# A change to a kernel

A Trainium2 kernel in raw Bass. Each change is traced through the code before it is run; then its result is given, and at the end why.

## The inputs

The reference program's inputs, by name, type and shape:

~~~text
x: float32 [4, 256, 256]
ctx_2048: float32 [4, 64, 256]
L0_attn_w_qkv: float32 [256, 768]
L0_attn_b_qkv: float32 [768]
L0_attn_w_o: float32 [256, 256]
L0_xattn_ln_w: float32 [256]
L0_xattn_ln_b: float32 [256]
L0_xattn_wq: float32 [2048, 256]
L0_xattn_wq_scale: float32 []
L0_xattn_q_in_scale: float32 [256]
L0_xattn_wqx: float32 [2048, 256]
L0_xattn_wqx_scale: float32 []
L0_xattn_qx_in_scale: float32 [256]
L0_xattn_wk: float32 [1024, 256]
L0_xattn_wk_scale: float32 []
L0_xattn_k_in_scale: float32 [256]
L0_xattn_wv: float32 [1024, 256]
L0_xattn_wv_scale: float32 []
L0_xattn_v_in_scale: float32 [256]
L0_xattn_w_kv_x: float32 [2048, 256]
L0_xattn_qln_w: float32 [128]
L0_xattn_qln_b: float32 [128]
L0_xattn_kln_w: float32 [128]
L0_xattn_kln_b: float32 [128]
L0_xattn_qxln_w: float32 [128]
L0_xattn_qxln_b: float32 [128]
L0_xattn_kxln_w: float32 [128]
L0_xattn_kxln_b: float32 [128]
L0_xattn_wproj: float32 [256, 4096]
L0_xattn_proj_w_scale: float32 []
L0_xattn_proj_in_scale: float32 []
L0_xattn_proj_smooth: float32 [4096]
L0_ffn_w_gate: float32 [256, 64]
L0_ffn_w_shared_up: float32 [256, 128]
L0_ffn_w_shared_down: float32 [64, 256]
L0_ffn_w_up: float32 [64, 256, 64]
L0_ffn_w_down: float32 [64, 32, 256]
L1_attn_Wq: float32 [256, 2048]
L1_attn_bq: float32 [2048]
L1_attn_Wcmp: float32 [256, 1]
L1_attn_bcmp: float32 [1]
L1_attn_Wk: float32 [256, 128]
L1_attn_bk: float32 [128]
L1_attn_Wv: float32 [256, 128]
L1_attn_bv: float32 [128]
L1_attn_Wlk: float32 [256, 2048]
L1_attn_blk: float32 [2048]
L1_attn_Wlv: float32 [256, 2048]
L1_attn_blv: float32 [2048]
L1_attn_qn_w: float32 [128]
L1_attn_kn_w: float32 [128]
L1_attn_Wo: float32 [2048, 256]
L1_attn_bo: float32 [256]
L1_xattn_context_lens: int32 [1]
L1_xattn_Wq: float32 [256, 256]
L1_xattn_bq: float32 [256]
L1_xattn_gq: float32 [256]
L1_xattn_Wk: float32 [256, 256]
L1_xattn_bk: float32 [256]
L1_xattn_gk: float32 [256]
L1_xattn_Wv: float32 [256, 256]
L1_xattn_bv: float32 [256]
L1_xattn_Wk_img: float32 [256, 256]
L1_xattn_bk_img: float32 [256]
L1_xattn_gk_img: float32 [256]
L1_xattn_Wv_img: float32 [256, 256]
L1_xattn_bv_img: float32 [256]
L1_xattn_Wo: float32 [256, 256]
L1_xattn_bo: float32 [256]
L1_ffn_W_router: float32 [8, 256]
L1_ffn_W_sgate: float32 [1, 256]
L1_ffn_Ws_gate_up: float32 [256, 1408]
L1_ffn_Ws_down: float32 [704, 256]
L1_ffn_We_gate_up: float32 [8, 256, 352]
L1_ffn_We_down: float32 [8, 176, 256]
~~~

## The kernel

This version passes the check below. Parts that the changes do not touch are left out, as marked.

~~~python
from contextlib import ExitStack
import concourse.bass as bass
from concourse import mybir
F32 = mybir.dt.float32
BF16 = mybir.dt.bfloat16
U16 = mybir.dt.uint16
ALU = mybir.AluOpType
ACT = mybir.ActivationFunctionType
AX_X = mybir.AxisListType.X
P = 128
B = 4
S = 256
H = 256
NT = S // P
HC = H // P
SC = 64
# ... lines 17 to 23 left out
N_SIDE = 8448
FE_AT = 0
AT_D = 6656
# ... lines 27 to 29 left out
    def f32(self, *shape):
        n = 1
        for d in shape:
            n *= d
        ap = self.arena[:, self.at:self.at + n]
        self.at += n
        assert self.at <= self.end, (self.at, self.end)
        if len(shape) == 1:
            return ap
        names = "abcd"[:len(shape)]
        return ap.rearrange(f"p ({' '.join(names)}) -> p {' '.join(names)}", **dict(zip(names, shape)))
# ... lines 41 to 51 left out
def rearr(d, k):
    return d.rearrange("(k p) n -> p k n", k=k)
def rows_of(g, turn, tiles):
    return g.x[:, bass.ts(turn, tiles * H)].rearrange("p (t n) -> p t n", t=tiles)
def norm_out(nc, after, ps_y, x, r, st, mv, tiles, var_ready, scale=None):
    if scale is None:
        after(nc.vector.tensor_tensor(r, ps_y, x, ALU.add))
    else:
        after(nc.vector.scalar_tensor_tensor(out=r, in0=ps_y, scalar=scale, in1=x, op0=ALU.mult, op1=ALU.add))
    for t in range(tiles):
        last = nc.vector.bn_stats(st[:, t, :], r[:, t, :])
    after(last)
    for t in range(tiles):
        last = nc.vector.bn_aggr(mv[:, t, :], st[:, t, :])
    after(last)
    nc.vector.tensor_scalar(mv[:, :, 1], mv[:, :, 1], EPS_LN, None, ALU.add).then_inc(var_ready, 1)
def norm_end(nc, g, r, mv, rstd, dst, tiles):
    def each(column):
        return column.unsqueeze(2).to_broadcast([P, tiles, H])
    nc.gpsimd.tensor_tensor(r, r, each(mv[:, :, 0]), ALU.subtract)
    nc.gpsimd.tensor_tensor(rstd, mv[:, :, 1], g.minus_half[:, 0:tiles], ALU.pow)
    nc.gpsimd.drain()
    return nc.gpsimd.tensor_tensor(dst, r, each(rstd), ALU.mult)
def attn0(nc, g, load):
    NH, HD = 16, 16
# ... lines 77 to 95 stand in the diff
        g.a_wqk, g.a_wv, g.a_wo, g.a_bqk, g.a_bv, g.mask_causal, g.ident, g.identb)
    with nc.Block() as block:
        @block.sync
        def _(sp):
            load(sp)
        @block.tensor
        def _(pe):
            pe.wait_ge(g.a_loaded, g.a_loads * 16)
            with pe.Fori(0, B) as b:
                pe.wait_ge(xb_ready, b + 1)
                for c in range(HC):
                    for t in range(NT):
                        last = nc.tensor.transpose(ps[:, 4, c * S + t * P:c * S + (t + 1) * P],
                                                   xb[:, t, c * P:(c + 1) * P], ident)
                last.then_inc(xt_ps, 1)
                pe.wait_ge(xt_ready, b + 1)
                for j in range(4):
                    if j >= 2:
                        pe.wait_ge(qk_ready, b * 4 + j - 1)
                    for half in range(2):
                        for k in range(HC):
                            c = 2 * j + half
                            last = nc.tensor.matmul(ps[:, 4 + j % 2, half * S:(half + 1) * S],
                                                    wqk[:, k, c * P:(c + 1) * P], xT[:, k, :],
                                                    start=k == 0, stop=k == HC - 1)
# ... lines 121 to 130 stand in the diff
                    bank, row, c = h % 2, 32 * (h % 4), h // 4
                    q, kk = qkT[row:row + HD, c, :], qkT[row:row + HD, 4 + c, :]
                    nc.tensor.matmul(ps[:, bank, 0:384], identb, mask, start=True, stop=False)
                    nc.tensor.matmul(ps[:, bank, 0:P], q[:, 0:P], kk[:, 0:P], start=False, stop=False)
# ... lines 135 to 176 stand in the diff
            act.wait_ge(g.a_loaded, g.a_loads * 16)
            with act.Fori(0, B) as b:
                nc.scalar.activation(xb, g.x[:, bass.ts(b, NT * H)].rearrange("p (t n) -> p t n", t=NT),
                                     ACT.Copy).then_inc(xb_ready, 1)
                act.wait_ge(xt_ps, b + 1)
                nc.scalar.activation(xT.rearrange("p c s -> p (c s)"), ps[:, 4, :],
                                     ACT.Copy).then_inc(xt_ready, 1)
                for j in range(4):
                    act.wait_ge(qk_ps, b * 4 + j + 1)
                    for half in range(2):
                        c = 2 * j + half
                        last = nc.scalar.activation(qkT[:, c, :], ps[:, 4 + j % 2, half * S:(half + 1) * S],
# ... lines 189 to 203 stand in the diff
            def after(_):
                nc.vector.drain()
# ... lines 206 to 213 stand in the diff
                    after(nc.vector.tensor_reduce(nmx[:, h, 1:2], ps[:, h % 2, P:384], AX_X, ALU.max,
# ... lines 215 to 242 stand in the diff
            nc.gpsimd.sem_inc(room_free, 1)
            pool.wait_ge(g.b_loaded, g.b_loads * 16)
            for b in range(B):
                if 1 in STAGES:
                    prep_xattn0(nc, g, b)
                    nc.gpsimd.drain().then_inc(g.b_prepared, 1)
                pool.wait_ge(var_ready, b + 1)
                norm_end(nc, g, r, mv, rstd, rows_of(g, b, NT), NT).then_inc(room_free, 1)
# ... lines 251 to 255 left out
HS = HT * P
def ffn(nc, g, pre, layer, load):
    ps, w = g.ps, Carve(g.work)
# ... lines 259 to 265 left out
    xb_ready, xt_ps, xt_ready, lg_ps, lg_exp, mask_ready, pos_ps, wt_in, wt_ps, wt_ready = g.sems(
        " ".join(pre + n for n in "xb xt_ps xt lg lg_exp mask pos wt_in wt_ps wt".split()))
    g_ps, u_ps, sg_ready, h_ready, y_ps, var_ready, room_free, lg_less = g.sems(
        " ".join(pre + n for n in "g u sg h y var room lg_less".split()))
    xb = w.f32(HT, H)
    xT = w.f32(HC, HS)
# ... lines 272 to 288 left out
    ident, tri, ones = g.ident, g.tri, g.onesb
    def banks(b):
        return (6, 6, 7) if b == 0 else (4, 0, 1)
    with nc.Block() as block:
# ... lines 293 to 296 left out
        def _(pe):
# ... lines 298 to 345 left out
            def spread(b, c):
                m = FROWS[c]
                out, cols = ps[0:m, 4 + c % 2, :], slice(c * P, c * P + m)
# ... lines 349 to 352 left out
            def down(b, t):
# ... lines 354 to 360 left out
                if t == HT - 1:
                    last.then_inc(y_ps, 1)
# ... lines 363 to 396 left out
        def _(act):
            def tokens(b):
                if b:
                    act.wait_ge(xt_ps, b)
                nc.scalar.activation(xb, rows_of(g, b, HT), ACT.Copy).then_inc(xb_ready, 1)
            def exps(b):
                if layer == 0:
                    act.wait_ge(lg_ps, b + 1)
                    lg = ps[:, banks(b)[1], 0:HT * NR].rearrange("p (t e) -> p t e", t=HT)
                    nc.scalar.activation(tmp, lg, ACT.Exp, scale=-1.0).then_inc(lg_exp, 1)
                else:
                    act.wait_ge(lg_less, b + 1)
                    nc.scalar.activation(tmp, tmp, ACT.Exp).then_inc(lg_exp, 1)
# ... lines 410 to 425 left out
        def _(dve):
            def after(_):
                nc.vector.drain()
# ... lines 429 to 499 left out
            for b in range(HB):
# ... lines 501 to 516 left out
                dve.wait_ge(y_ps, b + 1)
                dve.wait_ge(room_free, b + 1)
# ... lines 519 to 521 left out
        def _(pool):
            nc.gpsimd.sem_inc(room_free, 1)
            for b in range(HB):
                pool.wait_ge(var_ready, b + 1)
                norm_end(nc, g, r, mv, rstd, rows_of(g, b, HT), HT).then_inc(room_free, 1)
# ... lines 527 to 529 left out
def prep_xattn0(nc, g, part):
    names = (("q",), ("qx",), ("k", "kx"), ("v",))[part]
    for n in names:
# ... lines 533 to 540 left out
        if n != "v":
            for k in range(HC):
                cols = w[:, k, 0:heads * P].rearrange("p (h d) -> p h d", d=P)
                room = g.b_sums[:, 0:heads * P // 2].rearrange("p (h d) -> p h d", h=heads)
                half, src = P // 2, cols
                while half:
# ... lines 547 to 549 left out
                    half, src = half // 2, room
# ... lines 551 to 558 left out
def xattn0(nc, g, load):
    NH, G, HG = 16, 8, 4
    ps, w, w2 = g.ps, Carve(g.work), Carve(g.side, 4224)
    wq, wqx, wk, wv, wkx = (g.b_w[n][0] for n in "q qx k v kx".split())
    ident = g.ident
    start, z_ready, zt_ps, xk_ready, xm_ready, xq_ready, cond_ready, stats_ready, stats_rstd = g.sems(
        "b_start b_z b_zt b_xk b_xm b_xq b_cond b_stats b_stats_rstd")
    pj_ps, sq_ready, ms_ready, rr_ready, qn_ready, tq_ps, qt_ready, v_ps, v_ready = g.sems(
        "b_pj b_sq b_ms b_rr b_qn b_tq b_qt b_v_ps b_v")
    sc_ps, sm_ready, p_ready, pn_ready, pt_ps, pt_ready, o_ps = g.sems(
        "b_sc b_sm b_p b_pn b_pt_ps b_pt b_o")
    yq_ready, ym_ready, cq_ready, cq_used, var_ready, room_free = g.sems("b_yq b_ym b_cq b_cq_used b_var b_room")
# ... lines 571 to 581 left out
    pr = w.f32(2, 512)
    pT = w.f32(2, 512)
# ... lines 584 to 587 left out
    sp = w.f32(2, 512)
# ... lines 589 to 592 left out
    nmx = w.f32(2, 8)
    rs = w.f32(2, 8)
# ... lines 595 to 629 left out
    with nc.Block() as block:
# ... lines 631 to 634 left out
        def _(pe):
            pe.wait_ge(g.b_prepared, 4)
            with pe.Fori(0, B) as b:
# ... lines 638 to 659 left out
                def values_in(j):
                    t, half = j // 2, j % 2
                    if j == 0:
                        pe.wait_ge(xq_ready, b * 3 + 1)
                        pe.wait_ge(v_ready, b * 5 + 1)
# ... lines 665 to 694 left out
                def scores(n):
                    kind, h = tasks[n]
                    if n < 2:
                        pe.wait_ge(v_ready, b * 5 + 2 + n)
# ... lines 699 to 701 left out
                    if n >= 2:
                        pe.wait_ge(p_ready, b * NTASK + n - 1)
# ... lines 704 to 727 left out
                def values(n):
                    kind, h = tasks[n]
                    pe.wait_ge(pt_ready, b * NTASK + n + 1)
                    if n == 0:
                        pe.wait_ge(v_ready, b * 5 + 5)
                    m = next(m for m in range(NPAIR) if pair_end[m] >= n)
                    if m >= 1:
                        pe.wait_ge(yq_ready, b * NPAIR + m)
                    if kind == "c":
                        for k in range(NT):
                            last = nc.tensor.matmul(ps[:, 3, (h % 2) * S:(h % 2 + 1) * S],
                                                    v[:, k, (h // 2) * P:(h // 2 + 1) * P],
                                                    pT[:, n % 2, k * S:(k + 1) * S],
                                                    start=k == 0, stop=k == NT - 1)
                    else:
                        for i in range(2):
                            last = nc.tensor.matmul(ps[:, 3, i * S:(i + 1) * S],
                                                    vx[:, i, (h // 2) * P:(h // 2 + 1) * P],
                                                    pT[:, n % 2, 0:S], start=True, stop=True)
                    last.then_inc(o_ps, 1)
# ... lines 748 to 773 left out
        def _(act):
            act.wait_ge(g.b_prepared, 4)
            act.wait_ge(start, 1)
            with act.Fori(0, B) as b:
# ... lines 778 to 781 left out
                def turned(u):
# ... lines 783 to 794 left out
                    nc.scalar.activation(dst, ps[:, UNIT_BANK[u % 3], :].rearrange("p (h s) -> p h s", h=HG)[:, :, 0:rows],
                                         ACT.Identity, bias=g.b_norm[:, j + 1:j + 2],
                                         scale=g.b_norm[:, j:j + 1]).then_inc(qt_ready, 1)
                def values_out(j):
                    t, half = j // 2, j % 2
# ... lines 800 to 819 left out
                for n in range(NTASK + 2):
                    if n < NTASK:
# ... lines 822 to 825 left out
                        if kind == "c":
                            for t in range(NT):
                                last = nc.scalar.activation(pr[:, n % 2, t * S:(t + 1) * S],
                                                            ps[:, n % 2, t * S:(t + 1) * S], ACT.Exp,
                                                            bias=nmx[:, n % 2, t:t + 1],
                                                            accum_out=rs[:, n % 2, t:t + 1])
# ... lines 832 to 837 left out
                    if n >= 2 and n - 2 in pair_of:
# ... lines 839 to 842 left out
                        for i, c in enumerate(chunks_of(m)):
                            last = nc.scalar.activation(ybf[:, m % 2, i * S:(i + 1) * S],
                                                        ps[:, 3, i * S:(i + 1) * S], ACT.Copy,
                                                        scale=g.b_smooth[:, c:c + 1])
# ... lines 847 to 850 left out
                    if 1 <= n <= NTASK:
# ... lines 852 to 854 left out
                        cols = 512 if tasks[n - 1][0] == "c" else S
# ... lines 856 to 859 left out
            def after(_):
                nc.vector.drain()
# ... lines 862 to 1007 left out
def attn1(nc, g, load):
    NH, HG, NC, RATIO = 16, 4, 64, 4
    ps, w = g.ps, Carve(g.work)
    wq, wlk, wlv, wo, wck, wcv, wcmp = g.d_w
    bq, blk, blv, bck, bcv, bcmp, rope, rope_q, rope_k, rope_c, gain, bo = g.d_v
    ident, identb = g.ident, g.identb
# ... lines 1014 to 1017 left out
    sc_ps, sm_ready, p_ready, pn_ready, xs_ready, xe_ready, xm_ready, xr_ready, xn_ready, o_ps, cx_ready, cx_used = g.sems(
        " ".join("d_" + n for n in "sc sm p pn xs xe xm xr xn o cx cx_used".split()))
    var_ready, xbo_ready = g.sems("d_var d_xbo")
    xb = w.f32(NT, H)
    xT = w.f32(HC, S)
# ... lines 1023 to 1026 left out
    pr = w.f32(2, 384)
    pT = Carve(g.big, 5120, AT_D).f32(4, 384)
# ... lines 1029 to 1041 left out
    nmx, rs = w.f32(2, 2), w.f32(2, 2)
# ... lines 1043 to 1055 left out
    before = [("t", 0), ("u", 0), ("u", 1), ("c", 0), ("u", 2), ("u", 3)]
# ... lines 1057 to 1089 left out
    with nc.Block() as block:
# ... lines 1091 to 1094 left out
        def _(pe):
            def project_at(b, u):
# ... lines 1097 to 1100 left out
                cols = slice(k % 4 * 512, (k % 4 + 1) * 512)
# ... lines 1102 to 1158 left out
            with pe.Fori(0, B) as b:
# ... lines 1160 to 1184 left out
                def values(m):
                    pe.wait_ge(ring_out, NBEFORE + b * NRING + place[("x", m)] + 1)
                    if m == 0:
                        pe.wait_ge(cv_ready, b + 1)
                    if m:
                        pe.wait_ge(cx_ready, b * NPAIR + m)
                    if m % 2 == 0:
                        pe.wait_ge(pj_out, b * NU + 6 * (m // 2) + 6)
                    for i in range(2):
                        h = 2 * m + i
                        out = ps[:, 3, i * S:(i + 1) * S]
                        cols = slice((h % 4) * P, (h % 4 + 1) * P)
                        nc.tensor.matmul(out, cvp[:, i, :], pTs[:, m % 2, :], start=True, stop=False)
                        nc.tensor.matmul(out, v[:, h // 4 % 2, 0, cols], pT[:, h % 4, 0:S], start=False, stop=False)
                        last = nc.tensor.matmul(out[:, P:S], v[:, h // 4 % 2, 1, cols], pT[:, h % 4, S:384],
                                                start=False, stop=True)
                    last.then_inc(o_ps, 1)
# ... lines 1202 to 1234 left out
        def _(act):
# ... lines 1236 to 1243 left out
            def turned_at(b, e, i, n):
# ... lines 1245 to 1251 left out
                elif kind == "u":
# ... lines 1253 to 1256 left out
                    ins = nc.scalar.activation(dst, bank.rearrange("p (h s) -> p h s", h=HG), ACT.Copy,
                                               scale=gain[:, 0:1] if what == "q" else gain[:, 1:2])
# ... lines 1259 to 1287 left out
            with act.Fori(0, B) as b:
# ... lines 1289 to 1292 left out
                for n in range(NSLOT):
# ... lines 1294 to 1298 left out
                    if h is not None:
# ... lines 1300 to 1305 left out
                        nc.scalar.activation(pr[:, h % 2, 0:P], ps[:, h % 2, 0:P], ACT.Exp,
                                             bias=nmx[:, h % 2, 0:1], accum_out=rs[:, h % 2, 0:1])
                        nc.scalar.activation(pr[:, h % 2, P:384], ps[:, h % 2, P:384], ACT.Exp,
                                             bias=nmx[:, h % 2, 1:2], accum_out=rs[:, h % 2, 1:2])
# ... lines 1310 to 1332 left out
        def _(dve):
            def after(_):
                nc.vector.drain()
# ... lines 1336 to 1374 left out
            def entry_logits(s):
                dve.wait_ge(wl_ps, s + 1)
                nc.vector.tensor_scalar(wl, ps[:, PJ_BANK[1], 0:S], bcmp, None, ALU.add).then_inc(wl_in, 1)
# ... lines 1378 to 1391 left out
            def entries_in(s):
                dve.wait_ge(c_ps, s + 1)
                nc.vector.tensor_tensor(cks, ps[:, PJ_BANK[1], 0:P], bck, ALU.add).then_inc(c_in, 1)
                nc.vector.tensor_tensor(cvn, ps[:, PJ_BANK[1], P:2 * P], bcv, ALU.add).then_inc(cv_in, 1)
            def entries_meansq(s):
                dve.wait_ge(csq, s + 1)
                nc.vector.tensor_scalar(css, css, 1.0 / P, EPS_RMS, ALU.mult, ALU.add).then_inc(cms, 1)
# ... lines 1399 to 1415 left out
            with dve.Fori(0, B) as b:
# ... lines 1417 to 1426 left out
                for n in range(NSLOT):
# ... lines 1428 to 1430 left out
                    if h is not None:
                        dve.wait_ge(sc_ps, b * NH + h + 1)
# ... lines 1433 to 1448 left out
                    if 1 <= n <= NTASK and head_of(n - 1) is not None:
                        h = head_of(n - 1)
                        dve.wait_ge(p_ready, b * NH + h + 1)
# ... lines 1452 to 1455 left out
                        nc.vector.tensor_scalar(pr[:, h % 2, P:384], pr[:, h % 2, P:384], rs[:, h % 2, 1:2], None,
                                                ALU.mult).then_inc(pn_ready, 1)
# ... lines 1458 to 1463 left out
                    if n >= 3 and n % 3 == 0 and n // 3 - 1 < NPAIR:
# ... lines 1465 to 1470 left out
                        nc.vector.reciprocal(srs[:, m % 2, :], srs[:, m % 2, :]).then_inc(xr_ready, 1)
# ... lines 1472 to 1484 left out
        def _(pool):
# ... lines 1486 to 1497 left out
            def entries_rotated(s):
                pool.wait_ge(cn, s + 1)
                rotate(nc.gpsimd, cks.unsqueeze(1), rope_c, crot, 1).then_inc(cr, 1)
# ... lines 1501 to 1509 left out
            with pool.Fori(0, B) as b:
# ... lines 1511 to 1514 left out
                def sparse_in(m):
                    pool.wait_ge(p_ready, b * NH + 2 * m + 2)
# ... lines 1517 to 1529 left out
                for n in range(NSLOT):
# ... lines 1531 to 1536 left out
                    if n == E_SLOT:
                        pool.wait_ge(ent_ready, b + 2)
                        nc.gpsimd.tensor_tensor(r, rows_of(g, b, NT), bo.unsqueeze(1).to_broadcast([P, NT, H]),
                                                ALU.add).then_inc(xbo_ready, 1)
# ... lines 1541 to 1546 left out
                pool.wait_ge(var_ready, b + 1)
                norm_end(nc, g, r, mv, rstd, rows_of(g, b, NT), NT)
def xattn1(nc, g, load):
    NH, HD, NQ = 16, 16, 4
    ps, w = g.ps, Carve(g.work)
    wq, wk, wv, wo, condT, condT2, bq, bk, bv, bo, gq, gk = g.e_weights
    ident = g.ident
    xb_ready, xt_ps, xt_ready, q_ps, q_in, ss_ready, ms_ready, rq_ready, qp_ready, qt_ps, qt_ready = g.sems(
        "e_xb e_xt_ps e_xt e_q_ps e_q_in e_ss e_ms e_rq e_qp e_qt_ps e_qt")
    kv_ps, k_in, kss, kms, krq, kp_ready, kt_ps, kt_ready, cleared = g.sems(
        "e_kv_ps e_k_in e_kss e_kms e_krq e_kp e_kt_ps e_kt e_cleared")
    sc_ps, sm_ready, p_ready, pt_ps, pt_ready, o_ps, ctx_ready, ct_ps, ct_ready, y_ps, var_ready, xbo_ready = g.sems(
        "e_sc e_sm e_p e_pt_ps e_pt e_o e_ctx e_ct_ps e_ct e_y e_var e_xbo")
    xb = w.f32(NT, H)
    xT = w.f32(HC, S)
# ... lines 1562 to 1568 left out
    mx, rs = w.f32(NT, NH), w.f32(NT, NH)
    pr = w.f32(NT, NH * SC)
    pT = w.f32(NH * SC)
    ctx = w.f32(NT, H)
    ctxT = w.f32(HC, S)
# ... lines 1574 to 1581 left out
    with nc.Block() as block:
# ... lines 1583 to 1586 left out
        def _(pe):
# ... lines 1588 to 1625 left out
            with pe.Fori(0, B) as b:
                pe.wait_ge(qt_ready, b + 1)
                for t in range(NT):
# ... lines 1629 to 1632 left out
                    last.then_inc(sc_ps, 1)
                project(b + 1)
                for t in range(NT):
                    pe.wait_ge(p_ready, b * NT + t + 1)
                    if t:
                        pe.wait_ge(pt_ready, b * NT + t)
# ... lines 1639 to 1641 left out
                    last.then_inc(pt_ps, 1)
                    pe.wait_ge(pt_ready, b * NT + t + 1)
# ... lines 1644 to 1647 left out
                    last.then_inc(o_ps, 1)
                turn_queries(b + 1)
                pe.wait_ge(ctx_ready, b + 1)
# ... lines 1651 to 1654 left out
                last.then_inc(ct_ps, 1)
                pe.wait_ge(ct_ready, b + 1)
# ... lines 1657 to 1661 left out
                last.then_inc(y_ps, 1)
        @block.scalar
        def _(act):
            def tokens(s):
                nc.scalar.activation(xb, g.x_and_work[:, bass.ts(s, NT * H)].rearrange("p (t n) -> p t n", t=NT),
                                     ACT.Copy).then_inc(xb_ready, 1)
            def tokens_out(s):
                act.wait_ge(xt_ps, s + 1)
                nc.scalar.activation(xT.rearrange("p c s -> p (c s)"), ps[:, 7, :],
                                     ACT.Copy).then_inc(xt_ready, 1)
# ... lines 1672 to 1678 left out
            def queries_out(s):
                act.wait_ge(qt_ps, s + 1)
                nc.scalar.activation(qT.rearrange("p c s -> p (c s)"), bank2(4), ACT.Copy).then_inc(qt_ready, 1)
# ... lines 1682 to 1695 left out
            with act.Fori(0, B) as b:
                tokens(b + 1)
                tokens_out(b + 1)
                for t in range(NT):
                    act.wait_ge(sm_ready, b * NT + t + 1)
                    nc.scalar.activation(pr[:, t, :], pr[:, t, :], ACT.Exp, scale=HD ** -0.5).then_inc(p_ready, 1)
                for t in range(NT):
                    act.wait_ge(pt_ps, b * NT + t + 1)
                    if t:
                        act.wait_ge(o_ps, b * NT + t)
                    nc.scalar.activation(pT, bank2(4), ACT.Copy).then_inc(pt_ready, 1)
# ... lines 1707 to 1710 left out
        def _(dve):
            def after(_):
                nc.vector.drain()
# ... lines 1714 to 1720 left out
            def queries_in(s):
                dve.wait_ge(q_ps, s + 1)
                nc.vector.tensor_tensor(qs, ps[:, 7, :].rearrange("p (t n) -> p t n", t=NT), both(bq),
                                        ALU.add).then_inc(q_in, 1)
            def queries_meansq(s):
                dve.wait_ge(ss_ready, s + 1)
                nc.vector.tensor_scalar(ss, ss, 1.0 / H, EPS_RMS, ALU.mult, ALU.add).then_inc(ms_ready, 1)
# ... lines 1728 to 1732 left out
            nc.vector.tensor_tensor(qs, ps[:, 0, :].rearrange("p (t n) -> p t n", t=NT), both(bk),
                                    ALU.add).then_inc(k_in, 1)
# ... lines 1735 to 1745 left out
            nc.vector.tensor_scalar(ss, ss, 1.0 / H, EPS_RMS, ALU.mult, ALU.add).then_inc(kms, 1)
# ... lines 1747 to 1759 left out
            with dve.Fori(0, B) as b:
                for t in range(NT):
                    dve.wait_ge(sc_ps, b * NT + t + 1)
# ... lines 1763 to 1767 left out
                for t in range(NT):
                    dve.wait_ge(p_ready, b * NT + t + 1)
# ... lines 1770 to 1774 left out
                dve.wait_ge(o_ps, b * NT + NT)
                nc.vector.tensor_tensor(
                    ctx.rearrange("p t (h d) -> p (t h) d", d=HD), ps[:, 6, :].rearrange("p (a d) -> p a d", d=HD),
                    rs.rearrange("p t h -> p (t h)").unsqueeze(2).to_broadcast([P, NT * NH, HD]),
                    ALU.mult).then_inc(ctx_ready, 1)
                dve.wait_ge(ct_ps, b + 1)
                nc.vector.tensor_copy(ctxT.rearrange("p c s -> p (c s)"), ps[:, 7, :]).then_inc(ct_ready, 1)
                dve.wait_ge(y_ps, b + 1)
# ... lines 1783 to 1786 left out
        def _(pool):
# ... lines 1788 to 1795 left out
            with pool.Fori(0, B) as b:
                nc.gpsimd.drain()
                nc.gpsimd.tensor_tensor(r, rows_of(g, b, NT), both(bo), ALU.add).then_inc(xbo_ready, 1)
                root(ms_ready, rq_ready, b + 2)
                pool.wait_ge(var_ready, b + 1)
                norm_end(nc, g, r, mv, rstd, rows_of(g, b, NT), NT)
class Shared:
    def __init__(self, nc, ctx):
        self.nc, self.ctx, self.of_stage = nc, ctx, None
    def sems(self, names):
        if self.of_stage is not None:
            new = [self.nc.alloc_semaphore(name=n) for n in names.split()]
            self.of_stage += new
            return new
        return [self.ctx.enter_context(self.nc.semaphore(n)) for n in names.split()]
def build(nc, d, out):
    with ExitStack() as ctx:
        g = Shared(nc, ctx)
        def sb(name, shape, dt=F32):
            return ctx.enter_context(nc.sbuf_tensor(name, shape, dt))
        g.ps = ctx.enter_context(nc.psum_tensor("ps", [P, 8, 512], F32))
# ... lines 1817 to 1820 left out
        g.side = sb("side", [P, N_SIDE])
        consts = sb("consts", [P, N_CONSTS])
        cc = Carve(consts)
        g.ident = cc.f32(P)
        g.minus_half = cc.f32(8)
        cb = cc.bf16(2 * P + P + 384 + 512)
        g.identb, g.tri, g.onesb = cb[:, 0:P], cb[:, P:2 * P], cb[:, 2 * P:3 * P]
        g.zerosb = cb[:, 4 * P:5 * P]
        g.mask_causal, g.mask_sparse = cb[:, 3 * P:3 * P + 384], cb[:, 3 * P + 384:3 * P + 384 + 512]
# ... lines 1830 to 1836 stand in the diff
        g.b_wproj = wb.f32(32, H)
        (g.b_loaded, g.b_prepared) = g.sems("b_loaded b_prepared")
        g.b_loads = 6 + 8 + 8 + 3 + 2 + 1
# ... lines 1840 to 1846 stand in the diff
            f = Carve(g.side)
            fw = Carve(g.big, AT_D * layer)
            g.ffn_weights[layer] = [None, f.f32(HC, FN), f.f32(HC, FN), fw.f32(FC, H), fw.bf16(FN)]
            g.ffn_weights[layer][0] = fw.f32(HC, (64, 9)[layer])
            g.ffn_loaded[layer] = g.sems(" ".join(f"f{layer}_{n}_loaded" for n in ("in", "up", "down")))
        fe = Carve(g.big, FE_AT)
        g.e_weights = ([fe.f32(HC, H) for _ in range(4)] + [fe.f32(HC, B * SC), fe.f32(HC, B * P)]
                       + [fe.f32(H) for _ in range(6)])
        (g.e_loaded,) = g.sems("e_loaded")
        g.e_loads = 12
        def load_xattn0(sp):
            s = g.b_loaded
            for n in "q qx k kx v".split():
                sp.dma_start(g.b_w[n][0], rearr(d["b_w" + n], HC)).then_inc(s, 16)
            sp.dma_start(g.b_wproj, rearr(d["b_wproj"], 32)).then_inc(s, 16)
# ... lines 1862 to 1871 left out
            sp.dma_start(g.condT2, rearr(d["condT2"], HC)).then_inc(s, 16)
        fd, fs = Carve(g.big, AT_D), Carve(g.side)
        g.d_w = ([fd.f32(HC, 2048) for _ in range(3)] + [fd.f32(16, H)] + [fd.f32(HC, P) for _ in range(3)])
        bias = [fs.f32(2048) for _ in range(3)] + [fs.f32(P) for _ in range(2)] + [fs.f32(1)]
        g.d_v = bias + [fs.f32(5, P), fs.f32(NT, P), fs.f32(NT, P), fs.f32(P), fs.f32(2), fs.f32(H)]
        (g.d_loaded,) = g.sems("d_loaded")
        g.d_loads = 7 + 6 + 4
        def load_attn1(sp):
            s = g.d_loaded
            for n, dst in zip("wq wlk wlv wo wck wcv wcmp".split(), g.d_w):
                sp.dma_start(dst, rearr(d["d_" + n], 16 if n == "wo" else HC)).then_inc(s, 16)
# ... lines 1883 to 1891 left out
        def load_xattn1(sp):
            for n, dst in zip("wq wk wv wo condT condT2".split(), g.e_weights):
                sp.dma_start(dst, rearr(d[n if n[0] == "c" else "e_" + n], HC)).then_inc(g.e_loaded, 16)
            for n, dst in zip("bq bk bv bo gq gk".split(), g.e_weights[6:]):
                sp.dma_start(dst, d["e_" + n].partition_broadcast(P)).then_inc(g.e_loaded, 16)
        def load_ffn(sp, layer, gates=True, rest=True):
            wr, wg, wu, wd, sel = g.ffn_weights[layer]
            n, (s_in, s_up, s_down) = f"f{layer}_", g.ffn_loaded[layer]
            if gates:
                sp.dma_start(wg, rearr(d[n + "wg"], HC)).then_inc(s_in, 16)
            if rest:
                sp.dma_start(wr, rearr(d[n + "wr"], HC)).then_inc(s_in, 16)
                sp.dma_start(wu, rearr(d[n + "wu"], HC)).then_inc(s_up, 16)
# ... lines 1905 to 1908 left out
        with nc.Block() as block:
            @block.sync
            def _(sp):
                sp.dma_start(g.ident, d["ident"]).then_inc(c_loaded, 16)
                sp.dma_start(cb.bitcast(U16), d["constb"]).then_inc(c_loaded, 16)
                x_to = g.x[:, :].rearrange("p (t n) -> p t n", n=H)
                x_from = d["x"].rearrange("b (t p) n -> p (b t) n", p=P)
# ... lines 1916 to 1922 stand in the diff
                sp.wait_ge(c_loaded, 32)
                sp.wait_ge(x_loaded, 16)
                if 1 == STAGES[0]:
                    load_xattn0(sp)
                if 0 not in STAGES:
                    sp.wait_ge(g.x_rest, 16)
                if 0 not in STAGES:
                    sp.wait_ge(g.a_loaded, g.a_loads * 16)
# ... lines 1931 to 1988 left out
def bf16_bits(constants, width):
    import numpy as np
    out = np.zeros((constants.shape[0], width), np.float32)
    out[:, :constants.shape[1]] = constants
    return (out.view(np.uint32) >> 16).astype(np.uint16)
def host_layout(i):
    import numpy as np
    z = {}
    z["x"] = i["x"]
    z["ident"] = np.eye(P, dtype=np.float32)
    tri = (np.arange(P)[:, None] < np.arange(P)[None, :])
    q, k = np.arange(P)[:, None], np.arange(P)[None, :]
    causal, band = np.where(k <= q, 0, NEG), np.where(k >= q, 0, NEG)
    c = np.arange(64)[None, :]
    sparse = [np.where(4 * c + 3 <= q + t * P, 0, NEG) for t in range(NT)]
    constb = np.concatenate([np.eye(P), tri, np.ones((P, P)), causal, np.zeros((P, P)), causal,
                             causal, band, causal] + sparse, 1)
    z["constb"] = bf16_bits(constb, constb.shape[1])
    w = i["L0_attn_w_qkv"]
    qk = np.zeros((H, 32, 32), np.float32)
    qk[:, :, :16] = w[:, :512].reshape(H, 32, 16)
    z["a_wqk"] = qk.reshape(H, 1024)
# ... lines 2011 to 2019 stand in the diff
        z["b_ins_" + n] = i[f"L0_xattn_{n}_in_scale"].reshape(HC, P).T
        z["b_ws_" + n] = i[f"L0_xattn_w{n}_scale"].reshape(1)
    for n in "qln_w qln_b qxln_w qxln_b kln_w kln_b kxln_w kxln_b".split():
        z["b_" + n] = i["L0_xattn_" + n].reshape(P, 1)
    z["b_ln_w"], z["b_ln_b"] = (i["L0_xattn_ln_" + n].reshape(HC, P).T for n in "wb")
    z["b_smooth"] = i["L0_xattn_proj_smooth"].reshape(32, P).T
    z["b_ps_in"], z["b_ps_w"] = i["L0_xattn_proj_in_scale"].reshape(1), i["L0_xattn_proj_w_scale"].reshape(1)
    for n, m in zip("wq wlk wlv wo wck wcv bq blk blv bck bcv bcmp bo".split(),
                    "Wq Wlk Wlv Wo Wk Wv bq blk blv bk bv bcmp bo".split()):
        z["d_" + n] = i["L1_attn_" + m]
    z["d_wcmp"] = np.repeat(i["L1_attn_Wcmp"], P, axis=1)
    inv = (1.0 / 10000.0 ** (np.arange(32, dtype=np.float32) * np.float32(2.0 / 64))).astype(np.float32)
    pos = np.concatenate([np.arange(S), np.tile(4 * np.arange(64) + 3, 2)]).astype(np.float32)
    ang = pos[:, None] * inv[None, :]
    cos, sin = np.cos(ang), np.sin(ang)
    z["rope"] = np.concatenate([cos, cos, -sin, sin], 1).astype(np.float32).reshape(3, P, P).transpose(1, 0, 2)
    gains = []
    for n in ("qn_w", "kn_w"):
        a = i["L1_attn_" + n]
        gains.append(np.concatenate([a[:64], a[32:64], a[:32]]))
    z["d_gains"] = np.stack(gains)
    z["d_gain"] = np.stack([np.concatenate([np.ones(64, np.float32), i["L1_attn_" + n][64:]])
                            for n in ("qn_w", "kn_w")], 1)
    ct = i["ctx_2048"].reshape(B * SC, H).T
    z["condT"] = ct
    z["condT2"] = np.repeat(ct.reshape(H, B, 1, SC), 2, axis=2).reshape(H, B * P)
# ... lines 2046 to 2078 left out
~~~

## The check

Each version is built for the chip and then run in the instruction-level simulator with its race detector on. The run must end, and the outputs must be finite and agree with the reference within bounds. A version can fail by a data race, a semaphore race, a deadlock, NaN or inf, wrong values, a read of memory that it has not written, or a refusal by the build. The simulator fills memory that was never written with NaN and refuses most reads of bytes that still belong to an earlier tile.

## Change 1, to the kernel above

~~~diff
--- before.py
+++ after.py
@@ -77,19 +77,17 @@
     ps, w = g.ps, Carve(g.work)
     xb_ready, xt_ps, xt_ready, qk_ps, qk_ready, v_ps, v_ready = g.sems(
         "a_xb a_xt_ps a_xt a_qk_ps a_qk a_v_ps a_v")
-    sc_ps, mx_ready, p_ready, pt_ps, pt_ready, o_ps, ctx_ready, ct_ps, ct_ready, y_ps, var_ready, room_free = g.sems(
-        "a_sc a_mx a_p a_pt_ps a_pt a_o a_ctx a_ct_ps a_ct a_y a_var a_room")
+    sc_ps, mx_ready, p_ready, pn_ready, pt_ps, pt_ready, o_ps, ct_ready, y_ps, var_ready, room_free = g.sems(
+        "a_sc a_mx a_p a_pn a_pt_ps a_pt a_o a_ct a_y a_var a_room")
     xb = w.f32(NT, H)
     xT = w.f32(HC, S)
     qkT = w.f32(8, S)
-    v = w.f32(NT, H)
+    v = w.f32(NT, 2 * H)
     nmx = w.f32(NH, NT)
     rs = w.f32(NH, NT)
-    rinv = w.f32(NH, NT)
-    pr = w.f32(2, 384)
+    pr = w.f32(3, 384)
     pT = w.f32(2, 384)
-    ctx = w.f32(NT, H)
-    ctxT = w.f32(HC, S)
+    ctxT = w.f32(4, S)
     r = w.f32(NT, H)
     st, mv, rstd = w.f32(NT, 6), w.f32(NT, 2), w.f32(NT)
     wqk, wv, wo, bqk, bv, mask, ident, identb = (
@@ -121,10 +119,10 @@
                     last.then_inc(qk_ps, 1)
                 for t in range(NT):
                     for k in range(HC):
-                        last = nc.tensor.matmul(ps[:, 6, t * H:(t + 1) * H], xT[:, k, t * P:(t + 1) * P],
-                                                wv[:, k, :], start=k == 0, stop=k == HC - 1)
+                        last = nc.tensor.matmul(ps[:, 6 + t, :], xT[:, k, t * P:(t + 1) * P], wv[:, k, :], start=k == 0, stop=k == HC - 1)
                 last.then_inc(v_ps, 1)
                 pe.wait_ge(qk_ready, b * 4 + 4)
+                pe.wait_ge(v_ready, b + 1)
                 def scores(h):
                     if h >= 2:
                         pe.wait_ge(p_ready, b * NH + h - 1)
@@ -135,42 +133,33 @@
                     nc.tensor.matmul(ps[:, bank, P:384], q[:, P:S], kk[:, 0:S],
                                      start=False, stop=True).then_inc(sc_ps, 1)
                 def transposes(h):
-                    pe.wait_ge(p_ready, b * NH + h + 1)
+                    pe.wait_ge(pn_ready, b * NH + h + 1)
                     if h >= 2:
                         pe.wait_ge(pt_ready, b * NH + h - 1)
                     for j in range(3):
                         last = nc.tensor.transpose(ps[:, 2 + h % 2, j * P:(j + 1) * P],
-                                                   pr[:, h % 2, j * P:(j + 1) * P], ident)
+                                                   pr[:, h % 3, j * P:(j + 1) * P], ident)
                     last.then_inc(pt_ps, 1)
                 def values(h):
                     pe.wait_ge(pt_ready, b * NH + h + 1)
-                    if h == 0:
-                        pe.wait_ge(v_ready, b + 1)
-                    cols = slice(h * HD, (h + 1) * HD)
-                    nc.tensor.matmul(ps[:, 6, h * HD:(h + 1) * HD], pT[:, h % 2, 0:P], v[:, 0, cols],
-                                     start=True, stop=True)
-                    o1 = ps[:, 6, H + h * HD:H + (h + 1) * HD]
-                    nc.tensor.matmul(o1, pT[:, h % 2, P:2 * P], v[:, 0, cols], start=True, stop=False)
-                    nc.tensor.matmul(o1, pT[:, h % 2, 2 * P:384], v[:, 1, cols],
+                    row, c, cols = 32 * (h % 4), h // 4, slice(32 * h, 32 * h + 32)
+                    out = ps[row:row + 32, 6 + c // 2, (c % 2) * S:(c % 2 + 1) * S]
+                    nc.tensor.matmul(out, v[:, 0, cols], pT[:, h % 2, 0:S], start=True, stop=False)
+                    nc.tensor.matmul(out[:, P:S], v[:, 1, cols], pT[:, h % 2, S:384],
                                      start=False, stop=True).then_inc(o_ps, 1)
-                for h in range(NH + 2):
+                for h in range(NH + 3):
                     if h < NH:
                         scores(h)
-                    if 1 <= h <= NH:
-                        transposes(h - 1)
-                    if h >= 2:
-                        values(h - 2)
-                pe.wait_ge(ctx_ready, b + 1)
-                for c in range(HC):
+                    if 2 <= h < NH + 2:
+                        transposes(h - 2)
+                    if h >= 3:
+                        values(h - 3)
+                for half in range(2):
+                    pe.wait_ge(ct_ready, b * 2 + half + 1)
                     for t in range(NT):
-                        last = nc.tensor.transpose(ps[:, 4, c * S + t * P:c * S + (t + 1) * P],
-                                                   ctx[:, t, c * P:(c + 1) * P], ident)
-                last.then_inc(ct_ps, 1)
-                pe.wait_ge(ct_ready, b + 1)
-                for t in range(NT):
-                    for k in range(HC):
-                        last = nc.tensor.matmul(ps[:, 7, t * H:(t + 1) * H], ctxT[:, k, t * P:(t + 1) * P],
-                                                wo[:, k, :], start=k == 0, stop=k == HC - 1)
+                        for c in (2 * half, 2 * half + 1):
+                            last = nc.tensor.matmul(ps[:, t, 0:H], ctxT[:, c, t * P:(t + 1) * P], wo[:, c, :],
+                                                    start=c == 0, stop=c == 3)
                 last.then_inc(y_ps, 1)
         @block.scalar
         def _(act):
@@ -189,15 +178,26 @@
                                                     ACT.Identity, bias=bqk[:, c:c + 1],
                                                     scale=1.0)
                     last.then_inc(qk_ready, 1)
-                for h in range(NH):
-                    act.wait_ge(mx_ready, b * NH + h + 1)
+                for h in range(NH + 2):
+                    if h < NH:
+                        act.wait_ge(mx_ready, b * NH + h + 1)
+                        if h >= 3:
+                            act.wait_ge(pt_ps, b * NH + h - 2)
+                        nc.scalar.activation(pr[:, h % 3, 0:P], ps[:, h % 2, 0:P], ACT.Exp,
+                                             bias=nmx[:, h, 0:1], scale=HD ** -0.5, accum_out=rs[:, h, 0:1])
+                        nc.scalar.activation(pr[:, h % 3, P:384], ps[:, h % 2, P:384], ACT.Exp,
+                                             bias=nmx[:, h, 1:2], scale=HD ** -0.5,
+                                             accum_out=rs[:, h, 1:2]).then_inc(p_ready, 1)
                     if h >= 2:
                         act.wait_ge(pt_ps, b * NH + h - 1)
-                    nc.scalar.activation(pr[:, h % 2, 0:P], ps[:, h % 2, 0:P], ACT.Exp,
-                                         bias=nmx[:, h, 0:1], scale=HD ** -0.5, accum_out=rs[:, h, 0:1])
-                    nc.scalar.activation(pr[:, h % 2, P:384], ps[:, h % 2, P:384], ACT.Exp,
-                                         bias=nmx[:, h, 1:2], scale=HD ** -0.5,
-                                         accum_out=rs[:, h, 1:2]).then_inc(p_ready, 1)
+                        if h >= 4:
+                            act.wait_ge(o_ps, b * NH + h - 3)
+                        nc.scalar.activation(pT[:, h % 2, :], ps[:, 2 + h % 2, 0:384],
+                                             ACT.Copy).then_inc(pt_ready, 1)
+                for half in range(2):
+                    act.wait_ge(o_ps, b * NH + NH)
+                    nc.scalar.activation(ctxT[:, 2 * half:2 * half + 2, :].rearrange("p c s -> p (c s)"),
+                                         ps[:, 6 + half, :], ACT.Copy).then_inc(ct_ready, 1)
                 act.wait_ge(g.x_rest, 16)
         @block.vector
         def _(dve):
@@ -206,8 +206,8 @@
             dve.wait_ge(g.a_loaded, g.a_loads * 16)
             with dve.Fori(0, B) as b:
                 dve.wait_ge(v_ps, b + 1)
-                nc.vector.tensor_tensor(v, ps[:, 6, :].rearrange("p (t n) -> p t n", t=NT),
-                                        bv.unsqueeze(1).to_broadcast([P, NT, H]), ALU.add).then_inc(v_ready, 1)
+                nc.vector.tensor_tensor(v, ps[:, 6:8, :], bv.unsqueeze(1).to_broadcast([P, NT, 2 * H]),
+                                        ALU.add).then_inc(v_ready, 1)
                 def row_max(h):
                     dve.wait_ge(sc_ps, b * NH + h + 1)
                     nc.vector.tensor_reduce(nmx[:, h, 0:1], ps[:, h % 2, 0:P], AX_X, ALU.max, negate=True)
@@ -215,28 +215,20 @@
                                                        negate=True))
                     nc.vector.tensor_scalar(nmx[:, h, :], nmx[:, h, :], HD ** -0.5, None,
                                             ALU.mult).then_inc(mx_ready, 1)
-                def probs_out(h):
-                    dve.wait_ge(pt_ps, b * NH + h + 1)
-                    if h >= 2:
-                        dve.wait_ge(o_ps, b * NH + h - 1)
-                    nc.vector.tensor_copy(pT[:, h % 2, :], ps[:, 2 + h % 2, 0:384]).then_inc(pt_ready, 1)
+                def normed(h):
+                    dve.wait_ge(p_ready, b * NH + h + 1)
+                    after(nc.vector.reciprocal(rs[:, h, :], rs[:, h, :]))
+                    nc.vector.tensor_scalar(pr[:, h % 3, 0:P], pr[:, h % 3, 0:P], rs[:, h, 0:1], None, ALU.mult)
+                    nc.vector.tensor_scalar(pr[:, h % 3, P:384], pr[:, h % 3, P:384], rs[:, h, 1:2], None,
+                                            ALU.mult).then_inc(pn_ready, 1)
                 for h in range(NH + 1):
                     if h < NH:
                         row_max(h)
                     if h >= 1:
-                        probs_out(h - 1)
-                after(nc.vector.reciprocal(rinv, rs))
-                dve.wait_ge(o_ps, b * NH + NH)
-                nc.vector.tensor_tensor(
-                    ctx.rearrange("p t (h d) -> p t h d", h=NH),
-                    ps[:, 6, :].rearrange("p (t h d) -> p t h d", t=NT, h=NH),
-                    rinv.rearrange("p h t -> p t h").unsqueeze(3).to_broadcast([P, NT, NH, HD]),
-                    ALU.mult).then_inc(ctx_ready, 1)
-                dve.wait_ge(ct_ps, b + 1)
-                nc.vector.tensor_copy(ctxT.rearrange("p c s -> p (c s)"), ps[:, 4, :]).then_inc(ct_ready, 1)
+                        normed(h - 1)
                 dve.wait_ge(y_ps, b + 1)
                 dve.wait_ge(room_free, b + 1)
-                norm_out(nc, after, ps[:, 7, :].rearrange("p (t n) -> p t n", t=NT),
+                norm_out(nc, after, ps[:, 0:2, 0:H],
                          rows_of(g, b, NT), r, st, mv, NT, var_ready)
         @block.gpsimd
         def _(pool):
@@ -1830,7 +1822,7 @@
         g.condT2 = cc.f32(HC, B * P)
         g.b_ins, g.b_comb, g.b_ws = cc.f32(4, HC), cc.f32(4, HC), cc.f32(4)
         g.b_ln, g.b_norm, g.b_smooth, g.b_out_scale = cc.f32(2 * HC), cc.f32(8), cc.f32(32), cc.f32(2)
-        g.b_sums = g.side[:, 4224:4224 + 1024]
+        g.b_sums = g.side[:, N_SIDE - 1024:]
         wb = Carve(g.big)
         g.b_w = {"q": (wb.f32(HC, 2048), 16), "qx": (wb.f32(HC, 2048), 16), "k": (wb.f32(HC, 1024), 8),
                  "v": (wb.f32(HC, 1024), 8), "kx": (wb.f32(HC, 2048), 8)}
@@ -1840,7 +1832,7 @@
         (c_loaded, x_loaded, out_sem, g.tmp_sem) = g.sems("consts_loaded x_loaded out_sent tmp_sem")
         (g.a_loaded, g.x_rest) = g.sems("a_loaded x_rest_loaded")
         a = Carve(g.side)
-        g.a_wqk, g.a_wv, g.a_wo, g.a_bqk, g.a_bv = a.f32(HC, 1024), a.f32(HC, H), a.f32(HC, H), a.f32(8), a.f32(H)
+        g.a_wqk, g.a_wv, g.a_wo, g.a_bqk, g.a_bv = a.f32(HC, 1024), a.f32(HC, 2 * H), a.f32(4, H), a.f32(8), a.f32(2 * H)
         g.a_loads = 5
         g.ffn_weights, g.ffn_loaded = {}, {}
         for layer in range(2):
@@ -1916,7 +1908,7 @@
                 sp.dma_start(x_to[:, 0:NT], x_from[:, 0:NT]).then_inc(x_loaded, 16)
                 sp.dma_start(g.a_wqk, rearr(d["a_wqk"], HC)).then_inc(g.a_loaded, 16)
                 sp.dma_start(g.a_wv, rearr(d["a_wv"], HC)).then_inc(g.a_loaded, 16)
-                sp.dma_start(g.a_wo, rearr(d["a_wo"], HC)).then_inc(g.a_loaded, 16)
+                sp.dma_start(g.a_wo, rearr(d["a_wo"], 4)).then_inc(g.a_loaded, 16)
                 sp.dma_start(g.a_bqk, d["a_bqk"]).then_inc(g.a_loaded, 16)
                 sp.dma_start(g.a_bv, d["a_bv"].partition_broadcast(P)).then_inc(g.a_loaded, 16)
                 sp.dma_start(x_to[:, NT:], x_from[:, NT:]).then_inc(g.x_rest, 16)
@@ -2011,9 +2003,15 @@
     bqk = np.zeros((32, 32), np.float32)
     bqk[:, :16] = i["L0_attn_b_qkv"][:512].reshape(32, 16)
     z["a_bqk"] = np.ascontiguousarray(bqk.reshape(8, P).T)
-    z["a_wv"] = np.ascontiguousarray(w[:, 512:])
-    z["a_bv"] = i["L0_attn_b_qkv"][512:]
-    z["a_wo"] = i["L0_attn_w_o"]
+    wv = np.zeros((H, 16, 32), np.float32)
+    wv[:, :, :16] = w[:, 512:].reshape(H, 16, 16)
+    z["a_wv"] = wv.reshape(H, 512)
+    bv = np.zeros((16, 32), np.float32)
+    bv[:, :16] = i["L0_attn_b_qkv"][512:].reshape(16, 16)
+    z["a_bv"] = bv.reshape(512)
+    wo = np.zeros((16, 32, H), np.float32)
+    wo[:, :16] = i["L0_attn_w_o"].reshape(16, 16, H)
+    z["a_wo"] = wo.reshape(512, H)
     for n, m in zip("wq wqx wk wv wkx wproj".split(), "wq wqx wk wv w_kv_x wproj".split()):
         z["b_" + n] = i["L0_xattn_" + m].T
     for n in "q qx k v".split():
~~~

### Trace

1. Hunks in order.
 - attn0 head: semaphores `ctx_ready, ct_ps` go and `pn_ready` comes; `v` is (2, 512), `pr` has 3 slots, `ctxT` is (4, S); `rinv` and `ctx` go.
 - PE projection: values go to banks 6 and 7, 512 columns each; new `pe.wait_ge(v_ready, b + 1)` before the scores.
 - PE heads: transposes wait `pn_ready` and read `pr[:, h % 3]`; values give transposed context in 32-partition strips of banks 6 and 7; the loop has NH + 3 trips; y goes to banks 0 and 1.
 - ACT: exps into three slots, the `pT` copy, then two `ctxT` copies.
 - DVE: wider `v` add; `normed` replaces `probs_out`; the context scaling and copy go; the norm reads banks 0 and 1.
 - Build: `b_sums` moves to `N_SIDE - 1024`; `a_wv, a_wo, a_bv` grow; `a_wo` loads with k=4.
 - Host: zero-padded `wv, bv, wo`.

2. Names and space. The semaphore list has 11 variables and 11 strings. The work carve was 6770 words; now it is 512+512+2048+1024+32+32+1152+768+1024+512+12+4+2 = 7634, growth 864 words. The arena length is left out, so the total cannot be formed. Side weights end at 2048+1024+1024+8+512 = 4616 words. The old `b_sums` at 4224 would have been overlapped by them; the new range is 7424 to 8448, clear of them. For 16 heads prep uses `heads * P // 2` = 1024 words, exactly the range. Does xattn0's `Carve(g.side, 4224)` collide? Both old and new ranges lie above its start, and xattn0's PE and ACT wait `g.b_prepared, 4`, while the preparations are issued in attn0's own pool loop.

3. Data layout. Host `wv` has column 32h+d, zero for d of 16 and above; `bv` likewise, so padded `v` columns are 0. `row, c = 32 * (h % 4), h // 4` puts head h at row 32(h%4) of chunk c, global row 128c+row = 32h. `rearr(d["a_wo"], 4)` puts row 128k+p at partition p, chunk k, so head h's wo rows match. Chunk c lies in bank 6+c//2 at column (c%2)*256. ACT copies `ps[:, 6 + half, :]` to chunks 2half and 2half+1. Sixteen heads fill all four quadrants of four chunks, so no unwritten cell is read.

4. Value matmuls. `pT[:, h % 2, 0:S]` holds keys 0-127 for queries 0-255 (blocks 0 and 1); block 2 holds keys 128-255 for the second query tile. The first matmul gives [32, 256] with `start=True`, the second adds to `out[:, P:S]`. Does head 4's start harm head 0, same bank 6 and quadrant 0? The Trainium skill on PSUM says a start clears bits, not data, over bank × quadrants. Head 0's group is closed by `start=False, stop=True` before head 4 is issued, and its columns are not written again. Strips start at 0/32/64/96, legal column tiles, and K is the full 128, so different row tiles do not meet here. The v projection is 512 fp32 columns, exactly one bank.

5. y groups. Half 0 issues t=0 with c=0,1 in bank 0, then t=1 in bank 1; half 1 adds c=2,3. The open groups sit in separate banks, so neither start clears the other. `start=c==0` occurs once per bank.

6. First head trips at b=0. PE: scores 0 and 1; at h=2 scores(2) needs p 1, transposes(0) needs pn 1; at h=3 scores(3) needs p 2, transposes(1) pn 2, values(0) pt 1. ACT: exp0 (mx 1), exp1 (mx 2), exp2 (mx 3), then pt_ps 1 and copy 0. DVE: max0, max1, normed0 (p 1), max2 (sc 3), normed1. Exp2 needs max2, which needs scores(2), issued before transposes(0). No instruction here waits on a successor.

7. Middle trip h=10. ACT needs mx 11: DVE max10 follows normed8 (p 9, from exp8); scores(10) follows values(6) at PE trip 9, which needs pt 7, made by ACT at trip 8. Then `pt_ps` 8 frees `pr[1]` of head 7, whose transpose is at PE trip 9 behind pn 8. Copy 8 needs pt_ps 9 (PE trip 10, pn 9) and `o_ps` 7, from values(6). The chain advances. Last trips: ACT h=16 needs pt_ps 15 and o_ps 13, h=17 needs 16 and 14; PE issues transposes(15) and values(14) at 17, values(15) at 18. `o_ps` 16 then releases both `ctxT` copies. This is free of deadlock.

8. Slot reuse. `pT[1]`, copy of head 15: previous reader is head 13, whose completion is o_ps 14, the value waited on. `pr`: exp h waits for the transpose of head h-3, and `normed(h)` writes in place only after `p_ready` h+1. Crossing batches, exps 0-2 carry no slot wait, but ACT has already waited pt_ps 16(b+1). `rs[:, h]` is overwritten next batch only after `mx_ready`, issued by DVE after the old `normed`. Reciprocal to scalar read is separated by `after`, a drain. Both scalings are on DVE, and `pn_ready` rides on the second; the skill states VectorE's queue is strict FIFO and that a following op starts only once the pipe empties unless not held. Both halves start in the same quadrant; could the second overtake the first? It is behind it in the FIFO, so its increment comes after the first has completed.

9. Banks 0 and 1 now carry y. Could y meet an exp or max still reading? `ct_ready` follows `o_ps` 16, which descends from pn 16 and p 16, so those reads have ended. Could scores(0) of batch b+1 overwrite y while DVE reads it? PE passes `pe.wait_ge(v_ready, b + 1)`, raised by the next batch's `v` add, behind norm_out's drained read of `ps[:, 0:2, 0:H]`. Scores 0 and 1 have no p wait, so this new line is what orders them.

10. Banks 6 and 7. Values follow `v_ready`, so DVE has read the projection. Next projection follows PE's waits for ct_ready 2b+1 and 2b+2, so ACT has finished both banks. During half 0, PE writes banks 0 and 1 while ACT may read 7: different banks. `v` is rewritten after DVE's `y_ps` wait, hence after all value matmuls. `ctxT` is rewritten after all o_ps of the next batch, issued behind the old y matmuls on PE, whose matmuls complete in program order.

11. Removed waits. `ctx_ready` and `ct_ps` guarded `ctx` and its transposes, which are gone. `v_ready` at h==0 moved earlier. That earlier wait could stall PE only on DVE's old norm and `room_free`; pool supplies room b+1 after batch b-1's norm_end, and nothing there waits on new scores.

12. Operand check: DVE's `v` add has one PSUM input, two banks by 512; `bv` broadcasts from SBUF. ACT's 384 and 512 column copies stay in one bank.

13. No fault is found. The riskiest access is scores(0) and scores(1) on banks just used for y, closed by `pe.wait_ge(v_ready, b + 1)`. What remains open is the arena length and unseen users of the last 1024 side words. The forecast is a pass.

Verdict before the run: it passes the check (chance of passing: 88 in 100).

### Result

The version passed the check.

## Why change 1 passed

A near version failed with a data race:

~~~text
RaceCondition: Single-core race (core 0)
WRITE(side) without proper synchronization with prior op READ(side) which is DVE instruction #1, but this WRITE is only synchronized with DVE instructions through #0.
Prior Instruction I-598 : DVE TensorTensor wait:S[a_v_ps]>=R[DVE_tmp_595] out=[dt.float32@x_and_work_set+5120:[[18148, 128], [1, 1024]]] in=[dt.float32@ps_set+3072:[[4096, 128], [1, 1024]], dt.float32@side_set+4104:[[8448, 128], [0, 2], [1, 512]]] op=AluOpType.add  update:S[a_v]++1
[cut]
~~~

From that version to this one:

~~~diff
--- before.py
+++ after.py
@@ -1823,5 +1823,5 @@
         g.b_ins, g.b_comb, g.b_ws = cc.f32(4, HC), cc.f32(4, HC), cc.f32(4)
         g.b_ln, g.b_norm, g.b_smooth, g.b_out_scale = cc.f32(2 * HC), cc.f32(8), cc.f32(32), cc.f32(2)
-        g.b_sums = g.side[:, 4224:4224 + 1024]
+        g.b_sums = g.side[:, N_SIDE - 1024:]
         wb = Carve(g.big)
         g.b_w = {"q": (wb.f32(HC, 2048), 16), "qx": (wb.f32(HC, 2048), 16), "k": (wb.f32(HC, 1024), 8),
~~~

The easiest place to break was the side buffer. With the wider carve, `a.f32(HC, 2 * H), a.f32(4, H), a.f32(8), a.f32(2 * H)`, the weights take 2048+1024+1024+8+512 = 4616 words, and `g.a_bv` occupies 4104 to 4616. The previous weights ended at 3336, below the old `b_sums` start of 4224.

`b_sums` is the scratch (`room`) of `prep_xattn0`, which Pool calls once per batch inside attn0's own loop. In batch b that call comes before `pool.wait_ge(var_ready, b + 1)`, so none of the printed Pool waits orders it after the same batch's `v` add on DVE, which reads `bv`.

The near version kept `g.side[:, 4224:4224 + 1024]`. Words 4224 to 4616, 392 of `bv`'s 512, were then shared. Its message names the prior read: I-598, `side_set+4104`, waiting on `a_v_ps`, updating `a_v`. That is the bias add. The message cuts the writer off; likely it is a Pool scratch write of `prep_xattn0`.

`g.b_sums = g.side[:, N_SIDE - 1024:]` puts the scratch at 7424 to 8448, disjoint from 4616. It is the only line that differs between the two versions. The deciding rule, from the message, is that a write must be synchronised with the prior read of the same bytes.

On a chip. No chip run of this version is shown, and a pass in the simulator leaves that open.

The trace in hindsight. The forecast was right. Step 2 decided it: it summed 4616, saw that the old `b_sums` at 4224 "would have been overlapped", and placed the new range clear.

Step 2 has one false phrase: "Both old and new ranges lie above its start". The old range begins exactly at 4224, which is the start of `Carve(g.side, 4224)`.

Step 13 ranked the reuse of banks 0 and 1 as the riskiest access; the near run shows the side overlap failing, and no run of a version without the `v_ready` wait is shown.

The pass settles the two doubts left in step 13, on left-out lines: the arena length and, for the simulator only, other users of the last 1024 side words.

To carry over. When a change widens tensors carved from the start of a shared buffer, recompute their end against every fixed offset in that buffer, and check whether another engine uses that offset while the widened tensors are still being read.
